# A change to a kernel

A Trainium2 kernel in raw Bass. Each change is traced through the code before it is run; then its result is given, and at the end why.

## The inputs

From the reference program:

~~~python
kernel_name = 'mk_decoder_preln_d1_seqx_r4_b667c4'
~~~

The reference program's inputs, by name, type and shape:

~~~text
x: float32 [4, 512, 256]
ctx_1024: float32 [4, 1601, 256]
L0_attn_Wz_f: float32 [256, 256]
L0_attn_bz_f: float32 [256]
L0_attn_Wh_f: float32 [256, 256]
L0_attn_bh_f: float32 [256]
L0_attn_Wz_b: float32 [256, 256]
L0_attn_bz_b: float32 [256]
L0_attn_Wh_b: float32 [256, 256]
L0_attn_bh_b: float32 [256]
L0_attn_W_out: float32 [512, 256]
L0_attn_b_out: float32 [256]
L0_xattn_Wq: float32 [256, 256]
L0_xattn_Wk: float32 [256, 256]
L0_xattn_Wv: float32 [256, 256]
L0_ffn_Wq: float32 [256, 512]
L0_ffn_bq: float32 [512]
L0_ffn_bn_gamma: float32 [64]
L0_ffn_bn_beta: float32 [64]
L0_ffn_sub_key0: float32 [32, 32]
L0_ffn_sub_key1: float32 [32, 32]
L0_ffn_expert_down: float32 [256, 256]
L0_ffn_expert_up: float32 [256, 256]
~~~

## The kernel

This version passes the check below. Parts that the changes do not touch are left out, as marked.

~~~python
import itertools
import concourse.bass as bass
from concourse import mybir
from contextlib import ExitStack
F32 = mybir.dt.float32
F32R = mybir.dt.float32r
ALU = mybir.AluOpType
ACT = mybir.ActivationFunctionType
AX = mybir.AxisListType
P = 128
BATCH, SEQ, D = 4, 512, 256
TOKENS = BATCH * SEQ
TPB = SEQ // P
TILES = TOKENS // P
DC = D // P
# ... lines 16 to 23 left out
HEADS, QD = 8, 64
HALF = QD // 2
KEYS, TOPK, EXPERTS = 32, 4, 256
QC = HEADS * QD // P
# ... lines 28 to 30 left out
class Stage:
# ... lines 32 to 37 left out
    def sem(self, name):
        return self.sems.enter_context(self.nc.semaphore(f"{self.name}_{name}"))
# ... lines 40 to 54 left out
def split_products(pe, out, pairs):
    n = len(pairs)
    for i, ((lh, ll), (rh, rl)) in enumerate(pairs):
        pe.matmul(out, lh, rh, start=(i == 0), stop=False)
        pe.matmul(out, lh, rl, start=False, stop=False)
        last = pe.matmul(out, ll, rh, start=False, stop=(i == n - 1))
    return last
def rstd_tail(dve, link, ve, root, y, t, u, rstd):
    link(dve.reciprocal(y, root))
    link(dve.tensor_tensor(t, y, y, ALU.mult))
    link(dve.scalar_tensor_tensor(out=u, in0=t, scalar=-0.5, in1=ve, op0=ALU.mult, op1=ALU.mult))
    return dve.scalar_tensor_tensor(out=rstd, in0=u, scalar=1.5, in1=y, op0=ALU.add, op1=ALU.mult)
def stage_gru(nc, keep, d, ctx, sems):
# ... lines 68 to 70 left out
    st = Stage(nc, ctx, "gru", sems)
    LEFT = keep["moments_left"]
    ZB = 3
# ... lines 74 to 89 left out
    stats = st.sb("stats", [P, TILES, 6])
# ... lines 91 to 95 left out
    pP = keep["pQ"]
    pOs = [bank.rearrange("p (t d) -> p t d", d=D) for bank in (keep["pR"][:, DC], keep["pA"][:])]
    GATES = ("Wz_f", "Wh_f", "Wz_b", "Wh_b")
    ld_x0 = [st.sem(f"ld_x0{t}") for t in range(TPB)]
    ld_x = [st.sem(f"ld_x{b}") for b in range(BATCH)]
    ld_w = [st.sem(f"ld_{n}") for n in GATES]
    ld_wa, ld_wv, ld_bias, ld_bout, ld_wout = (
        st.sem(n) for n in ("ld_wa", "ld_wv", "ld_bias", "ld_bout", "ld_wout"))
    xn0_ready, x0T_mm, x0Th_ready, x0Tl_ready, mhalf_set = (
        st.sem(n) for n in ("xn0_ready", "x0T_mm", "x0Th_ready", "x0Tl_ready", "mhalf_set"))
    dve_chain, ident_set, ident_ready, table_set = (st.sem(n) for n in ("dve_chain", "ident_set", "ident_ready", "table_set"))
    ve_ready, root_ready, nbias_ready = st.sem("ve_ready"), st.sem("root_ready"), st.sem("nbias_ready")
    half_ready, offset1_ready, offset_ready = st.sem("half_ready"), st.sem("offset1_ready"), st.sem("offset_ready")
    wh_ready, wl_pool, wl_dve = st.sem("wh_ready"), st.sem("wl_pool"), st.sem("wl_dve")
    prep_mm, prep_hi, prep_lo = st.sem("prep_mm"), st.sem("prep_hi"), st.sem("prep_lo")
    xn_ready, xT_mm, xTh_ready, xTl_ready = (st.sem(n) for n in ("xn_ready", "xT_mm", "xTh_ready", "xTl_ready"))
    proj_mm, gates, g_ready, zg_ready, h_ready = (
        st.sem(n) for n in ("proj_mm", "gates", "g_ready", "zg_ready", "h_ready"))
    ve2_ready, q0_mm, q0_high, q0_low = (st.sem(n) for n in ("ve2_ready", "q0_mm", "q0_high", "q0_low"))
    xb_ready, out_mm, x2_ready = st.sem("xb_ready"), st.sem("out_mm"), st.sem("x2_ready")
    ld_piece = [st.sem(f"ld_piece{n}") for n in range(RAW)]
    piece_hi, piece_lo, pad_set = st.sem("piece_hi"), st.sem("piece_lo"), st.sem("pad_set")
# ... lines 118 to 151 left out
    def gpsimd(pool):
# ... lines 153 to 187 left out
        for b in range(BATCH):
            for u in range(UNITS):
# ... lines 190 to 208 left out
                for t in biased(b, u):
                    xb = x_all[:, b * TPB + t]
                    pool.tensor_tensor(xb, xb, bout[:], ALU.add).then_inc(xb_ready, 1)
        piece_lows(range(LATE, BATCH * UNITS))
    def scalar(act):
# ... lines 214 to 231 left out
        def normalise(b, tiles):
# ... lines 233 to 238 left out
            elif b > 2:
# ... lines 240 to 296 left out
    def vector(dve):
        chained = [0]
        def link(ins):
            chained[0] += 1
            ins.then_inc(dve_chain, 1)
            dve.wait_ge(dve_chain, chained[0])
        def moments(tiles, out, stat):
            for t in tiles:
                last = dve.bn_stats(stat[:, t], x_all[:, t])
            link(last)
            for t in tiles:
                last = dve.bn_aggr(out[:, t], stat[:, t])
            link(last)
# ... lines 310 to 320 left out
        def variances(b):
# ... lines 322 to 324 left out
            moments(range(b * TPB, (b + 1) * TPB), mv1, stats)
# ... lines 326 to 328 left out
            dve.tensor_scalar(ve[:, b * TPB:(b + 1) * TPB], mv1[:, b * TPB:(b + 1) * TPB, 1], LN_EPS, None,
                              ALU.add).then_inc(ve_ready, 1)
        for t in range(TPB):
            dve.wait_ge(ld_x0[t], 16)
            last = dve.bn_stats(stats[:, t], x_all[:, t])
        link(last)
        for t in range(TPB):
            last = dve.bn_aggr(mv1[:, t], stats[:, t])
        link(last)
        dve.tensor_scalar(ve[:, 0:TPB], mv1[:, 0:TPB, 1], LN_EPS, None, ALU.add).then_inc(ve_ready, 1)
# ... lines 339 to 349 left out
        dve.tensor_scalar(bias_half[:], bias[:], 0.5, None, ALU.add).then_inc(half_ready, 1)
        variances(1)
        weight_low(2)
        def candidate(n):
# ... lines 354 to 358 left out
            dve.scalar_tensor_tensor(out=g[:, u % 2], in0=hp, scalar=bias_half[:, 2 * way + 1, ch:ch + 1],
                                     in1=sg[:, u % 2], op0=ALU.add, op1=ALU.max).then_inc(g_ready, 1)
        dve.wait_ge(half_ready, 1)
        candidate(0)
        def scan(b, u):
# ... lines 364 to 368 left out
            keepg, add = c[:, n % ZB], z[:, n % ZB]
            if u >= DC:
                keepg, add = c[:, n % ZB, ::-1], z[:, n % ZB, ::-1]
            dve.tensor_tensor_scan(hT[:, b % 2, u], keepg, add, 0.0, ALU.mult, ALU.add).then_inc(h_ready, 1)
        def residual(b, half):
# ... lines 374 to 376 left out
            dve.tensor_tensor(xb, pOs[half], xb, ALU.add).then_inc(x2_ready, 1)
        def new_moments(b):
            dve.wait_ge(x2_ready, 2 * (b + 1))
            tiles = slice(b * TPB, (b + 1) * TPB)
            moments(range(b * TPB, (b + 1) * TPB), mv2, stats2)
            dve.tensor_scalar(nmean[:, tiles], mv2[:, tiles, 0], -1.0, None, ALU.mult)
            dve.tensor_scalar(ve[:, tiles], mv2[:, tiles, 1], LN_EPS, None, ALU.add).then_inc(ve2_ready, 1)
# ... lines 384 to 417 left out
    def tensor(pe):
# ... lines 419 to 432 left out
        def first_projection():
            cols, out = slice(0, P), pP[:, 0]
            pe.wait_ge(wh_ready, 1)
            for k in range(DC):
                pe.wait_ge(x0Th_ready, k + 1)
                pe.matmul(out, wh[:, 0, k, cols], xTh[:, 0, k], start=(k == 0), stop=False)
            pe.wait_ge(wl_dve, 1)
            for k in range(DC):
                pe.matmul(out, wl[:, 0, k, cols], xTh[:, 0, k], start=False, stop=False)
            for k in range(DC):
                pe.wait_ge(x0Tl_ready, k + 1)
                last = pe.matmul(out, wh[:, 0, k, cols], xTl[:, 0, k], start=False, stop=(k == DC - 1))
# ... lines 445 to 468 left out
        def first_queries():
            pe.wait_ge(xTl_ready, BATCH)
            for c in range(DC):
                split_products(pe, pT[:, c], [
# ... lines 473 to 481 left out
        for b in range(BATCH):
            if b >= 1:
                pe.wait_ge(xTl_ready, b)
            for j in range(2 * UNITS):
# ... lines 486 to 496 left out
                cols = slice(ch * P, (ch + 1) * P)
                if n in (1, 2 * DC, 2 * DC + 1):
                    pe.wait_ge(wh_ready, 2 * way + m + 1)
                    for i, part in enumerate(((wh, xTh), (wh, xTl), (wl, xTh))):
# ... lines 501 to 504 left out
                        for k in range(DC):
                            last = pe.matmul(pP[:, n % 4], part[0][:, 2 * way + m, k, cols], part[1][:, 0, k],
# ... lines 507 to 512 left out
                split_products(pe, pP[:, n % 4], [
                    ((wh[:, 2 * way + m, k, cols], wl[:, 2 * way + m, k, cols]),
# ... lines 515 to 522 left out
def stage_attention(nc, keep, d, ctx, sems):
# ... lines 524 to 577 left out
    st = Stage(nc, ctx, "att", sems)
    rstd3, mhalf = keep["rstd3"], keep["mhalf"]
    xT1, key, bq = keep["qT0"], keep["key"], keep["bq"]
# ... lines 581 to 588 left out
    stats = st.sb("stats", [P, TILES, 6])
# ... lines 590 to 595 left out
    pS, pA, pR = keep["pQ"], keep["pA"], keep["pR"]
    gru = keep["gru"]
    LASTB, UNITS = BATCH - 1, 2 * DC
    dve_chain, xn_ready = st.sem("dve_chain"), st.sem("xn_ready")
    root_ready, ve_ready, root3_ready, ve3_ready = (
        st.sem(n) for n in ("root_ready", "ve_ready", "root3_ready", "ve3_ready"))
    ld_piece = [st.sem(f"ld_piece{n}") for n in range(RAW)]
    piece_hi, piece_lo, pad_set = st.sem("piece_hi"), st.sem("piece_lo"), st.sem("pad_set")
    bank_full, bank_high, bank_free = st.sem("bank_full"), st.sem("bank_high"), st.sem("bank_free")
    score_mm, max_ready, exp_ready, rinv_ready = (st.sem(n) for n in ("score_mm", "max_ready", "exp_ready", "rinv_ready"))
    value_mm, value_high, value_low, x3_ready = (st.sem(n) for n in ("value_mm", "value_high", "value_low", "x3_ready"))
    zeroed, ld_key, ld_bq = st.sem("zeroed"), st.sem("ld_key"), st.sem("ld_bq")
    query_mm, query_read = st.sem("query_mm"), st.sem("query_read")
    keep["att"] = {"query_mm": query_mm, "query_read": query_read, "x3_ready": x3_ready, "root3_ready": root3_ready,
# ... lines 610 to 636 left out
        bank = pR[:, n % RING]
# ... lines 638 to 646 left out
    def wait_overwrite(eng, it):
# ... lines 648 to 650 left out
        elif kind == "X" and a >= 2:
            eng.wait_ge(bank_full, place[("Q", a - 1, DC - 1)] + 1)
        elif kind == "Q" and a >= 2:
            eng.wait_ge(score_mm, KB * TPB * (a - 1))
        elif kind == "P" and a >= 2:
            eng.wait_ge(value_mm, NG * (a // 2 * 2 - 1) + i + 1)
    def sync(sp):
# ... lines 658 to 662 left out
        sp.dma_start(bq[:], d["fbq"]).then_inc(ld_bq, 16)
# ... lines 664 to 698 left out
    def scalar(act):
# ... lines 700 to 715 left out
        def query(j):
# ... lines 717 to 719 left out
            if j < EVICTED:
                act.wait_ge(query_mm, j + 1)
                act.activation(keep["raw"][:, j], pS[:, j], ACT.Identity, bias=bq[:, j:j + 1]).then_inc(query_read, 1)
# ... lines 723 to 728 left out
        for g in range(TILES + 3):
# ... lines 730 to 732 left out
            for it in SLOTS[g]:
# ... lines 734 to 745 left out
                elif it[0] == "F":
                    query(it[2])
                elif it[0] == "V":
                    values_high(it[1] // 2)
                elif it[0] in "XQP":
# ... lines 751 to 754 left out
    def vector(dve):
# ... lines 756 to 760 left out
        def link(ins):
            dve.wait_ge(dve_chain, note(ins))
        def normalise(b):
# ... lines 764 to 769 left out
            for t in range(TPB):
                i = (b % BATCH) * TPB + t
                mv, by = (mv2, rstd) if b < BATCH else (mv3, rstd3)
                last = dve.tensor_scalar(xn[:, t], x_all[:, i], mv[:, i, 0:1], by[:, i:i + 1],
# ... lines 774 to 781 left out
        def output(g):
            n = place[("O", g, 0)]
            dve.wait_ge(bank_full, n + 1)
            dve.scalar_tensor_tensor(out=x_all[:, g], in0=pR[:, n % RING, 0:D], scalar=rinv[:, g % TPB:g % TPB + 1],
                                     in1=x_all[:, g], op0=ALU.mult, op1=ALU.add).then_inc(bank_free, 1)
# ... lines 787 to 792 left out
        def new_moments(g):
            dve.wait_ge(bank_free, place[("O", g, 0)] + 1)
            link(dve.bn_stats(stats[:, g], x_all[:, g]))
            dve.bn_aggr(mv3[:, g], stats[:, g]).then_inc(x3_ready, 1)
        def row_max(g):
# ... lines 798 to 809 left out
            link(dve.tensor_reduce(tmax[:, h:h + 1], mx[:, h], AX.X, ALU.max))
            dve.tensor_scalar(nmax[:, h:h + 1], tmax[:, h:h + 1], -ATT_SCALE, None, ALU.mult).then_inc(max_ready, 1)
        def left_moments(b):
            dve.wait_ge(gru["x2_ready"], 2 * (b + 1))
            left = range(b * TPB, (b + 1) * TPB)
            for t in left:
                last = dve.bn_stats(stats[:, t], x_all[:, t])
            link(last)
            for t in left:
                last = dve.bn_aggr(mv2[:, t], stats[:, t])
            link(last)
        def last_residual(half):
# ... lines 822 to 824 left out
            dve.tensor_tensor(x_all[:, a:a + 2], gru["pO"][half], x_all[:, a:a + 2], ALU.add)\
                .then_inc(gru["x2_ready"], 1)
        for g in range(TILES + 3):
            if 0 <= g - 1 < TILES:
                h = (g - 1) % 2
                dve.wait_ge(exp_ready, 2 * g)
                link(dve.tensor_tensor(rowsum[:, h:h + 1], part[:, h, 0:1], part[:, h, 1:2], ALU.add))
# ... lines 832 to 839 left out
            for it in SLOTS[g]:
# ... lines 841 to 844 left out
                elif it[0] == "S":
                    new_moments(it[1])
                elif it[0] == "V":
                    values_low(it[1] // 2)
                elif it[0] in "XQP":
                    low(it)
            if g == 2:
                left_moments(3)
                dve.tensor_scalar(ve[:, 2 * TPB:], mv2[:, 2 * TPB:, 1], LN_EPS, None, ALU.add).then_inc(ve_ready, 1)
# ... lines 854 to 857 left out
            if TPB < g < TILES and g % TPB == 3:
                a = g - 3 - TPB
                dve.wait_ge(x3_ready, a + TPB)
                dve.tensor_scalar(ve3[:, a:a + TPB], mv3[:, a:a + TPB, 1], LN_EPS, None, ALU.add)\
                    .then_inc(ve3_ready, 1)
    def tensor(pe):
# ... lines 864 to 881 left out
        def scores(g):
# ... lines 883 to 888 left out
            for j in range(KB):
# ... lines 890 to 898 left out
                split_products(pe, pS[:, j, 0:e - a], [
                    (tuple(q[:, k, t * P:(t + 1) * P] for q in qT[b % 2]),
                     (cTh[b % 2][:, k, a:e], cTl[b % 2][:, k, a:e])) for k in range(DC)]).then_inc(score_mm, 1)
        def item(it):
# ... lines 903 to 922 left out
            if kind == "F":
# ... lines 924 to 927 left out
                cols = slice(i * P, (i + 1) * P)
                split_products(pe, pS[:, i], [
                    ((keep["wqh"][:, k, cols], keep["wql"][:, k, cols]), (xT[0][:, k], xT[1][:, k]))
                    for k in range(DC)]).then_inc(query_mm, 1)
# ... lines 932 to 942 left out
            elif kind == "Q":
                pe.wait_ge(bank_free, place[("X", a, DC - 1)] + 1)
                last = split_products(pe, bank, [
                    ((Mh[:, k, i * P:(i + 1) * P], Ml[:, k, i * P:(i + 1) * P]), (xT[0][:, k], xT[1][:, k]))
                    for k in range(DC)])
            elif kind == "P":
# ... lines 949 to 953 left out
            else:
                pe.wait_ge(value_low, a // 2 + 1)
                cols = slice(a % 2 * P, (a % 2 + 1) * P)
                last = split_products(pe, bank[:, 0:D], [
                    ((vT[0][:, k, cols], vT[1][:, k, cols]), (WvTh[:, k], WvTl[:, k])) for k in range(DC)])
# ... lines 959 to 969 left out
def stage_ffn(nc, keep, d, ctx, sems):
    x_all, ident, mv3, rstd3, mhalf = (keep[n] for n in ("x", "ident", "mv3", "rstd3", "mhalf"))
    raw, pQ, key, bq = (keep[n] for n in ("raw", "pQ", "key", "bq"))
# ... lines 973 to 987 left out
    QS = BATCH * QC
    ES = BATCH * DC
    st = Stage(nc, ctx, "ffn", sems)
    att = keep["att"]
    for n in ("wqh", "wql"):
        st.sb(n, [P, DC, QC * P], F32R)
    st.sb("down", [P, DC, D])
    down = keep["down"]
    dnh, dnl = (st.sb(n, [P, DC, D], F32R) for n in ("dnh", "dnl"))
# ... lines 997 to 1003 left out
    pair = st.sb("pair", [P, P])
# ... lines 1005 to 1008 left out
    qT = st.sb("qT", [P, QC, TOKENS - SEQ])
    gT = st.sb("gT", [P, DC, TOKENS])
    xTs = [keep["xT0"], keep["qT0"]] + [[st.sb(f"xT{b}{n}", [P, DC, SEQ], F32R) for n in "hl"] for b in range(2, BATCH)]
    stats = st.sb("stats", [P, QS, 6])
    mv, avg = st.sb("mv", [P, 2]), st.sb("avg", [P, 2])
    nmean, diff, bve, brstd = (st.sb(n, [P, 1]) for n in ("nmean", "diff", "bve", "brstd"))
    bn = st.sb("bn", [P, 2])
    sq = st.sb("sq", [P, 2, QC, COLS])
# ... lines 1017 to 1026 left out
    first = st.sb("first", [P, 2, PER, HEADS, FIRSTS])
    prod = st.sb("prod", [P, PB, HEADS, EXPERTS])
    hT = st.sb("hT", [P, 2, DC, P])
    pT = pW = st.ps("pT", [P, DC, SEQ])
    pO, pS = pQ[:, 0:2], pQ[:, 2:4]
    pK = pN = st.ps("pK", [P, SEQ])
    pB = st.ps("pB", [P, SEQ])
    ny = pB[:, 128:128 + MOST]
    total = pB[:, 256:256 + PER * HALVES].rearrange("p (h s) -> p h s", s=2)
    inv = pB[:, 320:320 + PER * HALVES].rearrange("p (h s) -> p h s", s=2)
    lead = pB[:, 384:384 + PER * HEADS * FIRSTS].rearrange("p (t h i) -> p t h i", t=PER, i=FIRSTS)
    def query(c, a, e):
        return raw[:, c, a:e] if a < SEQ else qT[:, c, a - SEQ:e - SEQ]
    def expert_bank(m):
        return (pT[:, 0], pT[:, 1], pO[:, 0], pO[:, 1])[m % 4]
    ld_small, ld_up = st.sem("ld_small"), st.sem("ld_up")
    pair_ready, const_ready, dve_chain = (st.sem(n) for n in ("pair_ready", "const_ready", "dve_chain"))
    ve3_ready, rstd3_ready, k2_ready, kinv_ready, bve_ready, brstd_ready = (
        st.sem(n) for n in ("ve3_ready", "rstd3_ready", "k2_ready", "kinv_ready", "bve_ready", "brstd_ready"))
    down_high, down_low = st.sem("down_high"), st.sem("down_low")
    keyn_ready, key_mm, key_ready = st.sem("keyn_ready"), st.sem("key_mm"), st.sem("key_ready")
# ... lines 1048 to 1054 stand in the diff
    score_mm, s_ready, raised, top_ready, e_ready, picked_ready, near_ready = (
        st.sem(n) for n in ("score_mm", "s_ready", "raised", "top_ready", "e_ready", "picked_ready", "near_ready"))
    weights_ready, rest_ready, prod_done, pool_chain, part_pool, part_act, part_dve, weight_mm, h_ready, out_mm = (
        st.sem(n) for n in ("weights_ready", "rest_ready", "prod_done", "pool_chain", "part_pool", "part_act", "part_dve", "weight_mm",
                            "h_ready", "out_mm"))
    y_ready, y_added, stored = st.sem("y_ready"), st.sem("y_added"), st.sem("stored")
    x_high, x_low = st.sem("x_high"), st.sem("x_low")
    def wait_output(eng, i):
        if i < ADDED:
            eng.wait_ge(y_ready, i + 1)
        else:
            eng.wait_ge(y_added, i - ADDED + 1)
# ... lines 1067 to 1073 stand in the diff
        if n == 0 and c < ACT_CHUNKS:
            eng.wait_ge(sq_ready, c + 1)
        elif n < 2:
            eng.wait_ge(sq_pool, QC * n + c + 1 - ACT_CHUNKS)
        else:
            eng.wait_ge(sq_ready, ACT_CHUNKS + QC * (n - 2) + c + 1)
    def wait_query(eng, n, chunks):
        if n < FIRST_POOL:
            eng.wait_ge(q_ready_dve, QC * n + chunks)
        elif n < FIRST_ACT:
            eng.wait_ge(q_ready_pool, QC * (n - FIRST_POOL) + chunks)
        else:
            eng.wait_ge(q_ready_act, QC * (n - FIRST_ACT) + chunks)
    def weights_at(i):
        if i == 0:
            return 1
        return i // PER + 2 if i < LASTS else LASTS // PER + 2 + i - LASTS
    def last_sum(c):
        return (pW[:, (TILES - 1) % 2], pN)[c][:, 0:P]
    def outer(eng, i, a, b, factor=None):
        n, t = i // PER, i % PER
# ... lines 1095 to 1100 left out
    def wait_attention(eng):
        eng.wait_ge(att["query_mm"], QC)
# ... lines 1103 to 1114 left out
    def gpsimd(pool):
# ... lines 1116 to 1123 left out
        pool.memset(pair[:], 0.0).then_inc(pair_ready, 1)
        pool.memset(group_of[:], 0.0).then_inc(const_ready, 1)
        for n, off in enumerate((0, QD, -QD)):
            pool.wait_ge(pair_ready, n + 1)
            pool.affine_select(out=pair[:], in_=pair[:], compare_op=ALU.not_equal, fill=0.5, base=off,
                               pattern=[[-1, P]], channel_multiplier=1).then_inc(pair_ready, 1)
        pool.wait_ge(const_ready, 3)
        pool.wait_ge(pair_ready, 4)
        for q in range(4):
            pool.memset(group_of[q * HALF:(q + 1) * HALF, q:q + 1], 1.0).then_inc(const_ready, 1)
        pool.wait_ge(const_ready, 7)
        pool.tensor_copy(identr[:], ident[:]).then_inc(x_low, 1)
        for b in range(HALVED // TPB):
            tiles = slice(b * TPB, (b + 1) * TPB)
            pool.tensor_copy(xh[:, tiles], x_all[:, tiles]).then_inc(x_high, 1)
            pool.wait_ge(x_high, b + 1)
            for i in range(b * TPB, (b + 1) * TPB):
                pool.tensor_tensor(xl[i], x_all[:, i], xh[:, i].bitcast(F32), ALU.subtract).then_inc(x_low, 1)
        pool.wait_ge(bve_ready, 1)
        pool.tensor_tensor(brstd[:], bve[:], mhalf[:], ALU.pow).then_inc(brstd_ready, 1)
        pool.wait_ge(bn_ready, 1)
        for c in range(ACT_CHUNKS, QC):
# ... lines 1146 to 1152 stand in the diff
            for c in range(QC):
                q = query(c, n * COLS, (n + 1) * COLS)
                pool.tensor_scalar(q, q, bn[:, 0:1], bn[:, 1:2], ALU.mult, ALU.add).then_inc(q_ready_pool, 1)
        def selected(i):
            pool.wait_ge(picked_ready, i + 1)
            pool.tensor_tensor(near[:, (i // PER) % 2, i % PER], e[:, (i // PER) % 2, i % PER, :, REST:PAIR],
                               picked[:, i % 2], ALU.subtract).then_inc(near_ready, 1)
        def products(i, half):
            n, t = i // PER, i % PER
            if half == 0:
                pool.wait_ge(weights_ready, weights_at(i))
                if i >= PB:
                    pool.wait_ge(weight_mm, i - PB + 1)
                outer(pool, i, 0, HEADS // 2).then_inc(prod_done, 1)
            else:
                outer(pool, i, HEADS // 2, HEADS).then_inc(prod_done, 1)
        def part(i):
            pool.wait_ge(weights_ready, weights_at(i))
            pool.wait_ge(weight_mm, i - PB + 1)
            if i < TILES - 1:
                outer(pool, i, 0, SPLIT[i][0]).then_inc(part_pool, 1)
# ... lines 1174 to 1176 left out
            for h in range(1, SPLIT[i][0]):
                pool.wait_ge(pool_chain, h)
                added = pool.tensor_tensor(one, one, prod[:, i % PB, h], ALU.add)
                added.then_inc(pool_chain if h < SPLIT[i][0] - 1 else part_pool, 1)
        selected(0)
        for i in range(0, LASTS, PER):
            products(i, 0)
            if i == 0:
                selected(1)
            products(i, 1)
            selected(i + PER)
            products(i + 1, 0)
            selected(i + PER + 1)
            if i + 1 not in SPLIT:
                products(i + 1, 1)
        for i in range(LASTS, TILES):
            part(i)
    def scalar(act):
        def high(b):
            act.wait_ge(xT_mm, b - 1)
            for k in range(DC):
                last = act.activation(xTs[b][0][:, k], pT[:, k], ACT.Copy)
            last.then_inc(xTh_ready, 1)
        def evict(n):
# ... lines 1201 to 1206 stand in the diff
            b, c = m // DC, m % DC
            act.wait_ge(expert_mm, m + 1)
            act.activation(gT[:, c, b * SEQ:(b + 1) * SEQ], expert_bank(m), ACT.Gelu).then_inc(gelu_ready, 1)
        for n in range(EVICTED, QC):
            act.wait_ge(att["query_mm"], n + 1)
            evict(n)
        wait_attention(act)
        act.wait_ge(att["ld_key"], 112)
        for b in range(1, BATCH):
            for j in range(QC):
                evict(b * QC + j)
                if j == 1 and b + 1 < BATCH:
                    high(b + 1)
            if b == 1:
                act.activation(dnh[:], down[:], ACT.Copy).then_inc(down_high, 1)
        def expert_raw(m):
            b, c = m // DC, m % DC
            act.wait_ge(expert_mm, m + 1)
            act.activation(gT[:, c, b * SEQ:(b + 1) * SEQ], expert_bank(m), ACT.Copy).then_inc(expert_read, 1)
        def late_gelu(m):
            b, c = m // DC, m % DC
# ... lines 1228 to 1234 stand in the diff
                q = query(c, n * COLS, (n + 1) * COLS)
                act.activation(q, q, ACT.Identity, scale=bn[:, 0:1], bias=bn[:, 1:2])\
                    .then_inc(q_ready_act, 1)
        def squared(n):
            if n >= 2:
                act.wait_ge(norm_mm, n - 1)
            else:
                act.wait_ge(bn_ready, 1)
            for c in range(QC if n else ACT_CHUNKS):
                q = query(c, n * COLS, (n + 1) * COLS)
                if n >= 1:
                    wait_query(act, n, c + 1)
                    act.activation(sq[:, n % 2, c], q, ACT.Square).then_inc(sq_ready, 1)
                else:
                    act.activation(sq[:, 0, c], q, ACT.Square, scale=bn[:, 0:1], bias=bn[:, 1:2])\
                        .then_inc(sq_ready, 1)
        def norm_roots(k):
            act.wait_ge(n2_ready, k + 1)
            m = len(BATCHES[k]) * PER * HALVES
            act.activation(nroot[:, 0:m], n2[:, 0:m], ACT.Sqrt).then_inc(nroot_ready, 1)
        def exponentials(i):
# ... lines 1256 to 1268 left out
            n, t = i // PER, i % PER
            act.wait_ge(weights_ready, weights_at(i))
            if i == 0:
                act.wait_ge(const_ready, 3)
            if n >= 2:
                act.wait_ge(weight_mm, i - 2 * PER + 1)
            act.activation(spare[:, n % 2, t], share[:, n % 2, t], ACT.Copy, scale=-1.0,
                           accum_out=rest[:, n % 2, t, P - 1:P]).then_inc(rest_ready, 1)
        def head_products(i):
            n, t = i // PER, i % PER
            act.wait_ge(weights_ready, weights_at(i))
            act.wait_ge(weight_mm, i - PB + 1)
            for h in range(*SPLIT[i]):
                for j in range(FIRSTS):
                    last = act.activation(prod[:, i % PB, h, j * KEYS:(j + 1) * KEYS],
                                          near[:, n % 2, t, h, FIRSTS:NEAR], ACT.Copy,
                                          scale=first[:, n % 2, t, h, j:j + 1])
            last.then_inc(part_act, 1)
        squared(0)
        gelu(EARLY_GELU - 1)
        norm_roots(0)
# ... lines 1290 to 1297 stand in the diff
                exponentials(i + 1)
            if t == 0:
                if i == PER:
                    expert_raw(ES - 1)
# ... lines 1302 to 1307 stand in the diff
                squared(n + 3)
            if i == TILES - 1:
                head_products(LASTS - 1)
            if i - WEIGH - 1 >= 0:
# ... lines 1312 to 1324 stand in the diff
        read_output(ADDED - 1)
        head_products(LASTS + 1)
        leftover(LASTS + 1)
    def vector(dve):
        chained, lead_at = [0], [0]
        def note(ins):
            ins.then_inc(dve_chain, 1)
            chained[0] += 1
            return chained[0]
        def need(count):
            dve.wait_ge(dve_chain, count)
        def link(ins):
            need(note(ins))
        def normalise(b):
            for t in range(TPB):
                i = b * TPB + t
                last = dve.tensor_scalar(xn[:, b % 2, t], x_all[:, i], mv3[:, i, 0:1], rstd3[:, i:i + 1],
                                         ALU.subtract, ALU.mult)
            last.then_inc(xn_ready, 1)
        def low(b):
            dve.wait_ge(xTh_ready, b - 1)
            for k in range(DC):
# ... lines 1347 to 1352 stand in the diff
        wait_attention(dve)
        dve.wait_ge(att["ld_key"], 112)
        dve.tensor_scalar(ve3[:], mv3[:, TILES - TPB:, 1], LN_EPS, None, ALU.add).then_inc(ve3_ready, 1)
        normalise(2)
        for n in range(QC):
            moments(n)
        for b in range(1, BATCH):
            for j in range(QC):
                last = moments(b * QC + j)
                if j == 1 and b + 1 < BATCH:
                    low(b + 1)
                    if b == 1:
                        dve.wait_ge(rstd3_ready, 1)
                        normalise(3)
                    else:
                        dve.wait_ge(down_high, 1)
                        dve.tensor_tensor(dnl[:], down[:], dnh[:].bitcast(F32), ALU.subtract).then_inc(down_low, 1)
                if j == 1 and b == BATCH - 1:
                    dve.wait_ge(key_mm, 1)
                    dve.tensor_copy(keyT[:], pK[:, 0:P]).then_inc(key_ready, 1)
            if b == 1:
                link(dve.tensor_tensor(keysq[:], key[:], key[:], ALU.mult))
                link(dve.tensor_reduce(ku[:], keysq[:], AX.X, ALU.add))
                dve.tensor_scalar(k2[:], ku[:], NORM_EPS ** 2, None, ALU.max).then_inc(k2_ready, 1)
            if b == 2:
                dve.wait_ge(kinv_ready, 1)
                dve.tensor_scalar(keyn[:], key[:], kinv[:], None, ALU.mult).then_inc(keyn_ready, 1)
        link(last)
        dve.bn_aggr(mv[:], stats[:]).then_inc(mv_ready, 1)
        dve.wait_ge(avg_mm, 1)
        dve.tensor_scalar(avg[:, 1:2], pB[:, 1:2], BN_EPS, None, ALU.add)
        dve.tensor_scalar(nmean[:], pB[:, 0:1], -1.0, None, ALU.mult)
        link(dve.tensor_tensor(diff[:], mv[:, 0:1], pB[:, 0:1], ALU.subtract))
        dve.tensor_scalar(bve[:], diff[:], diff[:], avg[:, 1:2], ALU.mult, ALU.add).then_inc(bve_ready, 1)
        dve.wait_ge(ld_small, 16)
        dve.wait_ge(brstd_ready, 1)
        link(dve.tensor_tensor(bn[:, 0:1], affine[:, 0:1], brstd[:], ALU.mult))
        dve.tensor_scalar(bn[:, 1:2], bn[:, 0:1], nmean[:], affine[:, 1:2], ALU.mult, ALU.add).then_inc(bn_ready, 1)
        dve.wait_ge(bn_ready, 1)
        def normed():
            for c in (*range(ACT_CHUNKS, QC), *range(ACT_CHUNKS)):
# ... lines 1394 to 1399 stand in the diff
            m = len(BATCHES[k]) * PER * HALVES
            a = BATCHES[k][0] * PER * HALVES
            dve.wait_ge(norm_mm, BATCHES[k][-1] + 1)
            dve.tensor_scalar(n2[:, 0:m], pN[:, a:a + m], NORM_EPS ** 2, None, ALU.max).then_inc(n2_ready, 1)
        def inverse_norm_steps(k):
            m = len(BATCHES[k]) * PER * HALVES
            yy, t, u = ny[:, 0:m], nt[:, 0:m], nu[:, 0:m]
            dve.wait_ge(nroot_ready, k + 1)
            a = note(dve.reciprocal(yy, nroot[:, 0:m]))
            yield
            need(a)
            a = note(dve.scalar_tensor_tensor(out=t, in0=n2[:, 0:m], scalar=-0.5, in1=yy, op0=ALU.mult,
                                              op1=ALU.mult))
            yield
            need(a)
            a = note(dve.tensor_tensor(u, t, yy, ALU.mult))
            yield
            need(a)
            to = ninv[:, BATCHES[k][0] * PER:(BATCHES[k][-1] + 1) * PER].rearrange("p t g -> p (t g)")
            dve.scalar_tensor_tensor(out=to, in0=u, scalar=1.5, in1=yy, op0=ALU.add,
                                     op1=ALU.mult).then_inc(ninv_ready, 1)
# ... lines 1421 to 1448 left out
        def weight_steps(n, a=0, e=PER):
# ... lines 1450 to 1453 left out
            rows = slice(a * HEADS, e * HEADS)
            by = inv[:, rows].rearrange("p (t h) s -> p t h s", h=HEADS)
            shares = share[:, h, a:e, 0:HEADS * FIRSTS].rearrange("p t (h i) -> p t h i", i=FIRSTS)
            c = note(dve.tensor_reduce(total[:, rows], lists, AX.X, ALU.add))
# ... lines 1458 to 1466 left out
                                       ALU.mult))
            yield
            need(c)
            dve.tensor_tensor(first[:, h, a:e], shares, by[:, :, :, 0:1].broadcast_to(part), ALU.mult)\
                .then_inc(weights_ready, 1)
            if n * PER + e > LASTS - 1:
                dve.wait_ge(weights_ready, weights_at(n * PER + e - 1))
                lead_at[0] = note(dve.tensor_copy(lead[:, a:e], first[:, h, a:e]))
            yield
        def shared_products(i):
            n, t = i // PER, i % PER
            dve.wait_ge(weights_ready, weights_at(i))
            dve.wait_ge(weight_mm, i - PB + 1)
            need(lead_at[0])
            if i < TILES - 1:
                outer(dve, i, SPLIT[i][1], HEADS, lead[:, t]).then_inc(part_dve, 1)
                return
            link(outer(dve, i, SPLIT[i][1], HEADS, lead[:, t]))
            a, m, e = SPLIT[i][1], (SPLIT[i][1] + HEADS) // 2, HEADS
            link(dve.tensor_tensor(prod[:, i % PB, a:m], prod[:, i % PB, a:m], prod[:, i % PB, m:e], ALU.add))
            dve.tensor_tensor(prod[:, i % PB, a], prod[:, i % PB, a], prod[:, i % PB, a + 1], ALU.add)\
# ... lines 1488 to 1495 stand in the diff
                for c in range(DC):
                    dve.tensor_tensor(hT[:, i % 2, c], last_sum(c), gT[:, c, i * P:(i + 1) * P], ALU.mult)\
                        .then_inc(h_ready, 1)
                return
# ... lines 1500 to 1506 stand in the diff
        scaled(1)
        for i in range(TILES):
            n, t = i // PER, i % PER
            if t == 0:
                norm_batch = [k for k in range(2, len(BATCHES)) if n + 2 == BATCHES[k][-1]]
                steps = itertools.chain(weight_steps(n - 1, 1 if n == 1 else 0) if n >= 1 else iter(()),
                                        *(inverse_norm_steps(k) for k in norm_batch if i > 2))
            if i == 1:
                steps = weight_steps(0, 0, 1)
            if i == TILES - 1:
                steps = itertools.islice(final := weight_steps(n, 0, 1), 2)
            if 3 <= i + 1 < TILES:
                scaled(i + 1)
            dve.wait_ge(e_ready, 2 * i + 1)
            largest(i, 1, steps)
            if t == 0 and i > 2:
                for k in norm_batch:
                    squares(k)
            if i >= WEIGH:
                weigh(i - WEIGH)
# ... lines 1527 to 1529 left out
            if i == 0:
                squares(1)
            for _ in steps:
                pass
            if i == 2:
                squares(2)
# ... lines 1536 to 1549 left out
        shared_products(LASTS + 1)
        weigh(LASTS)
        for i in range(ADDED, TILES):
            if i == LASTS:
                weigh(LASTS + 1)
            dve.wait_ge(out_mm, i + 1)
            dve.tensor_tensor(x_all[:, i], pO[:, i % 2, 0:D], x_all[:, i], ALU.add).then_inc(y_added, 1)
    def tensor(pe):
        def transposes(b):
            pe.wait_ge(xn_ready, b - 1)
            if b >= 3:
                pe.wait_ge(xTl_ready, b - 2)
            for k in range(DC):
                for t in range(TPB):
                    last = pe.transpose(pT[:, k, t * P:(t + 1) * P], xn[:, b % 2, t, k * P:(k + 1) * P],
                                        ident[:])
            last.then_inc(xT_mm, 1)
        def expert_product(m):
            b, c = m // DC, m % DC
            if m < 2:
# ... lines 1570 to 1580 stand in the diff
                pe.wait_ge(n2_ready, k)
            for c in range(QC):
                wait_squares(pe, n, c)
                for t in range(PER):
                    a = (n * PER + t) * HALVES + 4 * c
                    last = pe.matmul(pN[:, a:a + 4], sq[:, n % 2, c, t * P:(t + 1) * P], group_of[:], start=True, stop=True)
            last.then_inc(norm_mm, 1)
        def scores(i):
            wait_query(pe, i // PER, QC)
            if i >= 2:
                pe.wait_ge(s_ready, i - 1)
            for c in range(QC):
                q = q0[:, c, i * P:(i + 1) * P] if i < PER else query(c, i * P, (i + 1) * P)
                last = pe.matmul(pS[:, i % 2, c * P:(c + 1) * P], q, keyT[:], start=True, stop=True)
            last.then_inc(score_mm, 1)
        def add_rest(i, to):
            pe.wait_ge(rest_ready, i + 1)
            return pe.matmul(to, rest[:, i // PER % 2, i % PER], ident[:], start=False, stop=True, is_transpose=True)
        def sum_heads(i):
            if i >= 2:
                pe.wait_ge(h_ready, i - 1)
# ... lines 1602 to 1628 left out
        def mix(i):
            if i >= 2:
                wait_output(pe, i - 2)
            else:
                pe.wait_ge(expert_read, ES - EARLY_GELU)
# ... lines 1634 to 1637 left out
            elif i < ADDED:
# ... lines 1639 to 1646 left out
        def dense(count):
            pe.wait_ge(expert_read, ES - EARLY_GELU)
            for m in range(count):
                pe.matmul(pO[:, 1], wqh[:, m % DC, 0:P], xTs[BATCH - 1][0][:, m % DC], start=True, stop=True)
        pe.wait_ge(att["bank_free"], att["last_x"])
        pe.wait_ge(att["query_read"], EVICTED)
        for b in range(1, BATCH):
            if b >= 2:
                pe.wait_ge(xTl_ready, b - 1)
            for j in range(QC):
                n = b * QC + j
                if n - 3 - EVICTED > 0:
                    pe.wait_ge(query_read, n - 3 - EVICTED)
                split_products(pe, pQ[:, n % 4], [
                    ((wqh[:, k, j * P:(j + 1) * P], wql[:, k, j * P:(j + 1) * P]),
                     (xTs[b][0][:, k], xTs[b][1][:, k])) for k in range(DC)]).then_inc(query_mm, 1)
                if j == 1 and b + 1 < BATCH:
                    transposes(b + 1)
                if j == 1 and b == BATCH - 1:
                    pe.wait_ge(keyn_ready, 1)
                    pe.transpose(pK[:, 0:P], keyn[:], ident[:]).then_inc(key_mm, 1)
# ... lines 1668 to 1689 stand in the diff
        for i in range(TILES):
            n, t = i // PER, i % PER
            if 4 <= i + 2 < TILES:
                scores(i + 2)
            if i == SUM + 1:
                dense(9)
            if t == 0 and 3 <= n + 2 < GROUPS:
                norms(n + 2)
            if WEIGH + 1 <= i:
# ... lines 1699 to 1705 stand in the diff
        mix(TILES - WEIGH - 1)
        for i in range(LASTS - 1, TILES - 1):
            sum_heads(i)
            mix(i - 1)
        sum_last()
        mix(TILES - 2)
        mix(TILES - 1)
    return sync, gpsimd, scalar, vector, tensor
def halves(at, keep, i):
    for n in ("cTh", "cTl"):
        keep.setdefault(n, []).append(at.sb(f"{n}{i}", [P, DC, CPAD], F32R))
    for n in ("cNh", "cNl"):
        keep.setdefault(n, []).append(at.sb(f"{n}{i}", [P, CT, D], F32R))
def program(nc, d):
    with ExitStack() as ctx:
        st = Stage(nc, ctx, "keep")
        keep = {"x": st.sb("x", [P, TILES, D]), "ident": st.sb("ident", [P, P]), "mv2": st.sb("mv2", [P, TILES, 2]),
                "mv3": st.sb("mv3", [P, TILES, 2]), "moments_left": BATCH - 2}
        for n in ("Mh", "Ml", "WvTh", "WvTl"):
            keep[n] = st.sb(n, [P, DC, D], F32R)
        keep["rstd3"] = st.sb("rstd3", [P, TILES])
        keep["mhalf"] = st.sb("mhalf", [P, 1])
        keep["key"] = st.sb("key", [P, P])
        keep["bq"] = st.sb("bq", [P, QC])
# ... lines 1730 to 1732 left out
        keep["pQ"] = st.ps("pQ", [P, 4, SEQ])
        with ExitStack() as late:
            over = Stage(nc, late, "over")
            for n in ("wqh", "wql"):
                keep[n] = over.sb(n, [P, DC, QC * P], F32R)
# ... lines 1738 to 1801 left out
~~~

## The check

Each version is built for the chip and then run in the instruction-level simulator with its race detector on. The run must end, and the outputs must be finite and agree with the reference within bounds. A version can fail by a data race, a semaphore race, a deadlock, NaN or inf, wrong values, a read of memory that it has not written, or a refusal by the build. The simulator fills memory that was never written with NaN and refuses most reads of bytes that still belong to an earlier tile.

## Change 1, to the kernel above

~~~diff
--- before.py
+++ after.py
@@ -1048,7 +1048,7 @@
     xn_ready, xT_mm, xTh_ready, xTl_ready = (st.sem(n) for n in ("xn_ready", "xT_mm", "xTh_ready", "xTl_ready"))
     query_mm, query_read, expert_mm, expert_read, gelu_ready = (
         st.sem(n) for n in ("query_mm", "query_read", "expert_mm", "expert_read", "gelu_ready"))
-    mv_ready, avg_mm, bn_ready = st.sem("mv_ready"), st.sem("avg_mm"), st.sem("bn_ready")
+    mv_ready, avg_mm, bn_ready, last_stats = (st.sem(n) for n in ("mv_ready", "avg_mm", "bn_ready", "last_stats"))
     sq_ready, sq_pool, norm_mm, n2_ready, nroot_ready, ninv_ready = (
         st.sem(n) for n in ("sq_ready", "sq_pool", "norm_mm", "n2_ready", "nroot_ready", "ninv_ready"))
     q_ready_dve, q_ready_pool, q_ready_act = (st.sem(n) for n in ("q_ready_dve", "q_ready_pool", "q_ready_act"))
@@ -1067,7 +1067,7 @@
     FIRST_POOL, FIRST_ACT = 2, 4
     LASTS = TILES - PER
     SPLIT = {LASTS - 1: (HEADS // 2, HEADS - 2), LASTS: (HEADS - 5, HEADS - 4), LASTS + 1: (HEADS - 5, HEADS - 4)}
-    EARLY_GELU = 4
+    EARLY_GELU = 3
     ACT_CHUNKS = 2
     ADDED = TILES - WEIGH
     def wait_squares(eng, n, c):
@@ -1146,7 +1146,7 @@
             pool.wait_ge(q_ready_dve, c - ACT_CHUNKS + 1)
             pool.tensor_tensor(sq[:, 0, c], q0[:, c], q0[:, c], ALU.mult).then_inc(sq_pool, 1)
         for c in range(QC):
-            pool.wait_ge(q_ready_dve, QC + QC)
+            pool.wait_ge(q_ready_dve, QC + c + 1)
             q = query(c, COLS, 2 * COLS)
             pool.tensor_tensor(sq[:, 1, c], q, q, ALU.mult).then_inc(sq_pool, 1)
         for n in range(FIRST_POOL, FIRST_ACT):
@@ -1201,6 +1201,8 @@
             b, j = n // QC, n % QC
             if n >= QC:
                 act.wait_ge(query_mm, n - QC + 1)
+            if n == QS - 1:
+                act.wait_ge(last_stats, 1)
             act.activation(query(j, b * SEQ, (b + 1) * SEQ), pQ[:, n % 4], ACT.Identity,
                            bias=bq[:, j:j + 1]).then_inc(query_read, 1)
         def gelu(m):
@@ -1228,7 +1230,7 @@
             act.wait_ge(expert_read, m - EARLY_GELU + 1)
             g = gT[:, c, b * SEQ:(b + 1) * SEQ]
             act.activation(g, g, ACT.Gelu).then_inc(gelu_ready, 1)
-        for m in range(EARLY_GELU - 1):
+        for m in range(DC):
             gelu(m)
         def normed(n):
             for c in range(QC):
@@ -1290,8 +1292,9 @@
         exponentials(0)
         exponentials(1)
         norm_roots(1)
+        expert_raw(EARLY_GELU)
         squared(2)
-        expert_raw(EARLY_GELU)
+        expert_raw(EARLY_GELU + 1)
         for i in range(TILES):
             n, t = i // PER, i % PER
             if 2 <= i + 1 < TILES:
@@ -1302,6 +1305,8 @@
                 for k in range(2, len(BATCHES)):
                     if n + 2 == BATCHES[k][-1]:
                         norm_roots(k)
+                        if k == 3:
+                            late_gelu(EARLY_GELU)
             if t == 1 and n + 3 < GROUPS:
                 if n + 3 >= FIRST_ACT:
                     normed(n + 3)
@@ -1312,13 +1317,13 @@
                 read_output(i - WEIGH - 1)
             if i == 1:
                 leftover(0)
-                for m in range(EARLY_GELU + 1, ES - 1):
+                for m in range(EARLY_GELU + 2, ES - 1):
                     expert_raw(m)
             if t == 0 and n >= 1:
                 for j in range(1 if n == 1 else i - PER, i):
                     leftover(j)
             if i == PER * BATCHES[-1][-1] - 2 * PER:
-                for m in range(EARLY_GELU, ES):
+                for m in range(EARLY_GELU + 1, ES):
                     late_gelu(m)
         head_products(LASTS)
         leftover(LASTS)
@@ -1347,6 +1352,12 @@
                 last = dve.tensor_tensor(xTs[b][1][:, k], pT[:, k], xTs[b][0][:, k].bitcast(F32), ALU.subtract)
             last.then_inc(xTl_ready, 1)
         def moments(n):
+            if n == QS - 1:
+                dve.wait_ge(query_mm, QS - QC)
+                dve.bn_stats(stats[:, n], pQ[:, n % 4]).then_inc(last_stats, 1)
+                dve.wait_ge(last_stats, 1)
+                means = stats[:, n, 1:6:3]
+                return dve.tensor_scalar(means, means, bq[:, n % QC:n % QC + 1], None, ALU.add)
             if n >= EVICTED:
                 dve.wait_ge(query_read, n - EVICTED + 1)
             return dve.bn_stats(stats[:, n], query(n % QC, n // QC * SEQ, (n // QC + 1) * SEQ))
@@ -1394,6 +1405,8 @@
                 dve.tensor_scalar(q0[:, c], query(c, 0, COLS), bn[:, 0:1], bn[:, 1:2], ALU.mult, ALU.add)\
                     .then_inc(q_ready_dve, 1)
             for c in range(QC):
+                if c == QC // 2:
+                    squares(0)
                 q = query(c, COLS, 2 * COLS)
                 dve.tensor_scalar(q, q, bn[:, 0:1], bn[:, 1:2], ALU.mult, ALU.add).then_inc(q_ready_dve, 1)
         def squares(k):
@@ -1488,8 +1501,8 @@
                 .then_inc(part_dve, 1)
         def weigh(i):
             dve.wait_ge(weight_mm, i + 1)
-            if i % (2 * TPB) == 0:
-                dve.wait_ge(gelu_ready, EARLY_GELU if i == 0 else ES)
+            if i % TPB == 0 and i <= 2 * TPB:
+                dve.wait_ge(gelu_ready, (EARLY_GELU, EARLY_GELU + 1, ES)[i // TPB])
             if i >= 2:
                 dve.wait_ge(out_mm, i - 1)
             if i == TILES - 1:
@@ -1500,7 +1513,6 @@
             dve.tensor_tensor(hT[:, i % 2], pW[:, i % 2, 0:DC * P].rearrange("p (c n) -> p c n", n=P),
                               gT[:, :, i * P:(i + 1) * P], ALU.mult).then_inc(h_ready, 1)
         normed()
-        squares(0)
         for _ in inverse_norm_steps(0):
             pass
         scaled(0)
@@ -1570,11 +1582,22 @@
                 pe.wait_ge(xTl_ready, BATCH - 2)
             elif m < 4:
                 pe.wait_ge(query_read, QS - 4 + m - 2 + 1 - EVICTED)
+            elif m < 4 + EARLY_GELU:
+                pe.wait_ge(gelu_ready, m - 3)
             else:
-                pe.wait_ge(gelu_ready, m - 3)
-            split_products(pe, expert_bank(m), [
-                ((dnh[:, k, c * P:(c + 1) * P], dnl[:, k, c * P:(c + 1) * P]), (xTs[b][0][:, k], xTs[b][1][:, k]))
-                for k in range(DC)]).then_inc(expert_mm, 1)
+                pe.wait_ge(expert_read, m - 3 - EARLY_GELU)
+            out, cols = expert_bank(m), slice(c * P, (c + 1) * P)
+            xs = xTs[b]
+            pe.matmul(out, dnh[:, 0, cols], xs[0][:, 0], start=True, stop=False)
+            pe.matmul(out, dnh[:, 0, cols], xs[1][:, 0], start=False, stop=False)
+            if m == 1:
+                pe.wait_ge(pair_ready, 4)
+                pe.wait_ge(mv_ready, 1)
+                pe.matmul(pB[:, 0:2], pair[:], mv[:], start=True, stop=True).then_inc(avg_mm, 1)
+            pe.matmul(out, dnl[:, 0, cols], xs[0][:, 0], start=False, stop=False)
+            pe.matmul(out, dnh[:, 1, cols], xs[0][:, 1], start=False, stop=False)
+            pe.matmul(out, dnh[:, 1, cols], xs[1][:, 1], start=False, stop=False)
+            pe.matmul(out, dnl[:, 1, cols], xs[0][:, 1], start=False, stop=True).then_inc(expert_mm, 1)
         def norms(n):
             k = [n in b for b in BATCHES].index(True)
             if k >= 1 and n == BATCHES[k][0]:
@@ -1668,22 +1691,19 @@
         pe.wait_ge(down_low, 1)
         expert_product(0)
         expert_product(1)
-        pe.wait_ge(pair_ready, 4)
-        pe.wait_ge(mv_ready, 1)
-        pe.matmul(pB[:, 0:2], pair[:], mv[:], start=True, stop=True).then_inc(avg_mm, 1)
         expert_product(2)
-        expert_product(3)
         pe.wait_ge(const_ready, 7)
         pe.wait_ge(key_ready, 1)
         norms(0)
         pe.wait_ge(query_read, QS - EVICTED)
         scores(0)
         scores(1)
+        expert_product(3)
         expert_product(4)
         norms(1)
         scores(2)
         scores(3)
-        for m in range(EARLY_GELU + 1, ES):
+        for m in range(EARLY_GELU + 2, ES):
             expert_product(m)
         norms(2)
         pe.wait_ge(ld_up, 16)
@@ -1699,7 +1719,7 @@
                 mix(i - WEIGH - 1)
             if 0 <= i - SUM:
                 if i == SUM:
-                    pe.wait_ge(expert_read, DC)
+                    pe.wait_ge(expert_read, DC + 1)
                 sum_heads(i - SUM)
             if i == SUM:
                 dense(4)
~~~

### Trace

1. The diff, in order.
- The semaphore `last_stats` is added, `EARLY_GELU` goes from 4 to 3, and Pool's wait for group 1 becomes `QC + c + 1`.
- ACT's `evict(15)` waits for `last_stats`. ACT's early gelu loop becomes `range(DC)`, `expert_raw(3)` and `expert_raw(4)` surround `squared(2)`, and `late_gelu(3)` is added at `k == 3`.
- DVE's `moments(15)` reads `pQ[:, 3]` directly and corrects the means. `squares(0)` moves inside `normed`, and `weigh` gets new gelu thresholds.
- PE's `expert_product` is unrolled with the `avg_mm` matmul inside m=1. Waits for m≥7, the place of product 3 and the wait at `SUM` change.

2. Counts. ES is 4*2=8 and QS is 4*4=16. `DC` is 2, so `range(DC)` gives gelu 0 and 1, and `gelu(EARLY_GELU - 1)` gives gelu 2. Raw copies are 3, 4, then `range(5, 7)`, then `expert_raw(7)` at i=PER, so `expert_read` ends at 5. The waits `ES - EARLY_GELU` in `mix` and `dense` ask for 5, which covers them all.

3. Does `moments(15)` read finished data? `query_mm` counts only batches 1 to 3, one per product, so QS-QC=12 means product 15 is complete in pQ bank 3. `bn_stats` increments `last_stats`, and ACT's `evict(15)` waits for it, so the two readers never share bank 3 at once. ACT's `evict(14)` uses bank 2. The Trainium skill's PSUM page says collisions are per bank and quadrant, reads against reads included; this order avoids one.

4. Are the statistics equal? Bias shifts means only. Indices `1:6:3` are 1 and 4, the two means of the even and odd halves, and spreads are unaffected. The update waits `last_stats` on DVE itself, so the read after write is fenced. `link(last)` then fences the `tensor_scalar` before `bn_aggr`. `bq` was loaded before ACT's earlier evictions, which DVE saw through `query_read` at `moments(14)`; ACT's own `ld_bq` wait is among the left-out lines.

5. DVE no longer waits for evict 15. Who relied on that? Its output is chunk 3, tokens 1536 to 2047, groups 6 and 7. DVE's `normed` touches groups 0 and 1, Pool touches 2 and 3. ACT's `normed(6)` reads it, and the same-queue order alone would not be enough. PE waits `query_read >= QS - EVICTED` before scores 0, then issues product 3; ACT's `expert_raw(3)` waits `expert_mm >= 4` before the tile loop. That chain orders evict 15 before groups 6 and 7 are read. PE's `scores(1)` writes pQ bank 3 after the same wait, so the bank is free of both readers.

6. Can evict 15 and `last_stats` deadlock? DVE before `moments(15)` needs `key_mm` and evict 14. PE issues the key transpose at b=3, j=1, and product 15 waits only for an older `query_read`. ACT finishes evict 14 first. No cycle appears.

7. The unrolled product. Six matmuls keep the order high-high, high-low, low-high for k=0, then k=1, with start on the first and stop on the last. The inserted matmul clears pB's bank, while m=1 accumulates in pT bank 1. A start clears bits only in its own bank, so the open sum survives. PE stalls there on `mv_ready`, which needs only query products and `last_stats`, both upstream. `gelu(1)` comes later and does not feed `mv_ready`.

8. Bank reuse by experts. Banks cycle pT0, pT1, pQ0, pQ1.
- m=3 writes pQ1, with query_read at least 14-EVICTED: evict 13 is done.
- m=4, 5, 6 wait `gelu_ready` 1, 2, 3, for readers gelu 0, 1, 2.
- m=7 waits `expert_read` 7-3-3=1, the reader `expert_raw(3)`.
- At `SUM`, the wait for 3 covers raw 3, 4, 5, so both pT banks are free.

9. Can product 7 hang? It needs ACT to pass exponentials 0 and 1 and `norm_roots(1)`. `norm_roots(1)` needs DVE's `squares(1)` at i=0, and this needs PE's `norms(1)`, issued before product 5. Scores 2 and 3 also precede product 5. `squared(2)` comes after `expert_raw(3)`, so its later consumer `norms(2)` is no obstacle.

10. `squares(0)` within `normed`. It runs after group 1's chunks 0 and 1. It waits `norm_mm` for `BATCHES[0]`, whose definition is left out. Were group 1 in batch 0, it would block itself; but batch 1's roots precede `squared(2)`, so batch 1 ends by group 1, which leaves batch 0 as group 0 alone. `norms(0)` uses q0 squares from ACT and Pool; Pool waits 1 and 2, matching DVE's order 2, 3, 0, 1. `norms(0)` precedes `scores` on PE and asks nothing of group 1. `squares` is defined before `normed()` is called. Pool's new thresholds 5 to 8 match chunks 0 to 3.

11. Gelu against `weigh`. Tiles 0 to 3 need gelu 0 and 1, threshold 3 covers them. Tiles 4 to 7 need 2 and 3, threshold 4. Tiles 8 on need all, threshold 8. Increment order is 0, 1, 2, then 3 at k=3, then 4 to 7. `late_gelu(3)` waits `expert_read` 1, the later ones 2 to 5, each the matching copy. Does k=3 exist early enough? Group 4's inverse norms must be ready by `scaled(8)` at i=7, so the batch with group 4 is rooted by n=3. With batch 2 handled at i=2, this is batch 3 at ACT's i=6 or sooner. `weigh(4)` comes at i=4+WEIGH; WEIGH is left out, but ACT's work through i=6 does not rest on a later DVE tile in the printed lines.

12. Forecast. The riskiest new access is DVE's direct read of pQ bank 3, with the dropped wait on evict 15. `last_stats` and the chain `query_read`, `expert_mm >= 4` close both. The remaining doubt lies in `BATCHES` and `WEIGH`, which are left out. A pass is expected.

Verdict before the run: it passes the check (chance of passing: 86 in 100).

### Result

The version passed the check. It also gave the right result on a Trainium2 chip.

## Why change 1 passed

A near version failed with a data race:

~~~text
PsumBankConflict: PSUM bank conflict (core 0): Activation READ(keep_pQ) and the earlier DVE READ(keep_pQ) both use PSUM bank 3, partitions 0-31, and nothing orders them: the earlier instruction is DVE instruction #456 and engine Activation is only synchronized with DVE instructions through #451.
Prior Instruction I-2660 : DVE BNStats wait:S[ffn_query_mm]>=12 out=[dt.float32@ffn_stats_set+90:[[96, 128], [1, 6]]] in=[dt.float32@keep_pQ_set+1536:[[2048, 128], [1, 512]]]  update:S[ffn_dve_chain]++1
[cut]
~~~

From that version to this one:

~~~diff
--- before.py
+++ after.py
@@ -1049,5 +1049,5 @@
     query_mm, query_read, expert_mm, expert_read, gelu_ready = (
         st.sem(n) for n in ("query_mm", "query_read", "expert_mm", "expert_read", "gelu_ready"))
-    mv_ready, avg_mm, bn_ready = st.sem("mv_ready"), st.sem("avg_mm"), st.sem("bn_ready")
+    mv_ready, avg_mm, bn_ready, last_stats = (st.sem(n) for n in ("mv_ready", "avg_mm", "bn_ready", "last_stats"))
     sq_ready, sq_pool, norm_mm, n2_ready, nroot_ready, ninv_ready = (
         st.sem(n) for n in ("sq_ready", "sq_pool", "norm_mm", "n2_ready", "nroot_ready", "ninv_ready"))
@@ -1202,4 +1202,6 @@
             if n >= QC:
                 act.wait_ge(query_mm, n - QC + 1)
+            if n == QS - 1:
+                act.wait_ge(last_stats, 1)
             act.activation(query(j, b * SEQ, (b + 1) * SEQ), pQ[:, n % 4], ACT.Identity,
                            bias=bq[:, j:j + 1]).then_inc(query_read, 1)
@@ -1353,5 +1355,6 @@
             if n == QS - 1:
                 dve.wait_ge(query_mm, QS - QC)
-                link(dve.bn_stats(stats[:, n], pQ[:, n % 4]))
+                dve.bn_stats(stats[:, n], pQ[:, n % 4]).then_inc(last_stats, 1)
+                dve.wait_ge(last_stats, 1)
                 means = stats[:, n, 1:6:3]
                 return dve.tensor_scalar(means, means, bq[:, n % QC:n % QC + 1], None, ALU.add)
~~~

The riskiest place is the last query product. `moments(15)` now reads `pQ[:, 3]` directly on DVE once `query_mm` reaches QS - QC = 16 - 4 = 12. ACT's `evict(15)` reads the same bank once `query_mm` reaches 15 - 4 + 1 = 12. Both engines are released by the same count, and that count orders neither against the other.

The near version had exactly this. Its message names the DVE `BNStats`, waiting `S[ffn_query_mm]>=12` and updating `ffn_dve_chain`, and an Activation read of `keep_pQ` in bank 3, synchronized with DVE only through #451 while the read is #456. `link(...)` made only DVE wait.

This version increments `last_stats` on the `bn_stats` itself, and `act.wait_ge(last_stats, 1)` stands before `evict(15)`. The two reads are therefore ordered. DVE waits on the same semaphore before it corrects the means, so the fence that `link` gave is kept.

The deciding rule is in the message and in the Trainium skill's PSUM page: two engines may not be in one bank and quadrant together, even when both only read. That page measured status 1004 and mostly wrong data for such overlapping reads. The near version on a chip: not run. This version also gave the right result on a chip.

The trace in hindsight. The forecast was right, and step 3 decided it: the 12/12 release and the `last_stats` order are the pair in the message. Step 7 is false in "needs only query products and `last_stats`": before `mv_ready`, DVE also waits on `query_read`, `xTh_ready`, `rstd3_ready`, `down_high`, `key_mm` and `kinv_ready`. The printed order still puts the `key_mm` and `down_high` producers ahead of product 1, so the finding stands. Step 10 (contents of `BATCHES`) and step 11 (`WEIGH`, the place of k=3) inferred left-out definitions; the pass settles that neither hangs. Step 4 left the `ld_bq` wait to unseen lines, and the clean run settles that too. The counts of steps 2, 8 and 9 recount correctly.

To carry over. When a change makes a second engine read a PSUM bank directly instead of the evicted copy, check that one reader waits for a completion increment of the other; waiting for the same matmul count orders neither, and a wait on the reader's own engine does not help.
